# A change to a kernel

A Trainium2 kernel in raw Bass. Each change is traced through the code before it is run; then its result is given, and at the end why.

## The inputs

From the reference program:

~~~python
kernel_name = 'mk_conv_preact_d4_conv_nchw1024_r4_f8f649'
~~~

The reference program's inputs, by name, type and shape:

~~~text
x: float32 [32, 256, 14, 14]
L0_conv_w1: float32 [8, 64, 256, 1, 1]
L0_conv_w2: float32 [8, 64, 64, 3, 3]
L0_conv_w3: float32 [8, 256, 64, 1, 1]
L0_conv_r1_w: float32 [256, 8]
L0_conv_r1_b: float32 [8]
L0_conv_r2_w: float32 [64, 8]
L0_conv_r2_b: float32 [8]
L0_conv_r3_w: float32 [64, 8]
L0_conv_r3_b: float32 [8]
L0_conv_bn1_g: float32 [64]
L0_conv_bn1_b: float32 [64]
L0_conv_bn1_m: float32 [64]
L0_conv_bn1_v: float32 [64]
L0_conv_bn2_g: float32 [64]
L0_conv_bn2_b: float32 [64]
L0_conv_bn2_m: float32 [64]
L0_conv_bn2_v: float32 [64]
L0_conv_bn3_g: float32 [256]
L0_conv_bn3_b: float32 [256]
L0_conv_bn3_m: float32 [256]
L0_conv_bn3_v: float32 [256]
L1_conv_in_proj_w: float32 [768, 256]
L1_conv_in_proj_b: float32 [768]
L1_conv_dw_w: float32 [256, 1, 3]
L1_conv_dw_b: float32 [256]
L1_conv_dbc_w: float32 [34, 256]
L1_conv_dbc_b: float32 [34]
L1_conv_A_log: float32 [2, 8]
L1_conv_Dparam: float32 [2]
L1_conv_mobius: float32 [2, 4]
L1_conv_out_proj_w: float32 [256, 256]
L1_conv_out_proj_b: float32 [256]
L2_conv_conv1_w: float32 [64, 256]
L2_conv_conv1_b: float32 [64]
L2_conv_bn1_g: float32 [64]
L2_conv_bn1_b: float32 [64]
L2_conv_bn1_m: float32 [64]
L2_conv_bn1_v: float32 [64]
L2_conv_off_w: float32 [18, 64, 3, 3]
L2_conv_off_b: float32 [18]
L2_conv_dconv_w: float32 [64, 64, 3, 3]
L2_conv_dconv_b: float32 [64]
L2_conv_bn2_g: float32 [64]
L2_conv_bn2_b: float32 [64]
L2_conv_bn2_m: float32 [64]
L2_conv_bn2_v: float32 [64]
L2_conv_conv2_w: float32 [256, 64]
L2_conv_conv2_b: float32 [256]
L2_conv_bn3_g: float32 [256]
L2_conv_bn3_b: float32 [256]
L2_conv_bn3_m: float32 [256]
L2_conv_bn3_v: float32 [256]
L3_conv_w1: float32 [64, 256, 1, 1]
L3_conv_w2: float32 [64, 64, 3, 3]
L3_conv_w3: float32 [256, 64, 1, 1]
L3_conv_g1: float32 [64]
L3_conv_b1: float32 [64]
L3_conv_m1: float32 [64]
L3_conv_v1: float32 [64]
L3_conv_g2: float32 [64]
L3_conv_b2: float32 [64]
L3_conv_m2: float32 [64]
L3_conv_v2: float32 [64]
L3_conv_g3: float32 [256]
L3_conv_b3: float32 [256]
L3_conv_m3: float32 [256]
L3_conv_v3: float32 [256]
~~~

## The kernel

This version passes the check below. Parts that the changes do not touch are left out, as marked.

~~~python
from contextlib import ExitStack
import concourse.bass as bass
from concourse import mybir
ALU = mybir.AluOpType
ACT = mybir.ActivationFunctionType
AX = mybir.AxisListType
F32 = mybir.dt.float32
BATCH, CH, HW = 32, 256, 14
N = HW * HW
G = 2
GROUPS = BATCH // G
CC = CH // 128
W = G * N
MID = 64
EXPERTS = 8
TAPS = 9
HEADS, STATE = 2, 8
HD = CH // HEADS
DBC = 1 + 2 * STATE
HT = N // 2
HR = HW // 2
# ... lines 22 to 26 left out
PAD = HW + 2
XD = HD + DBC
# ... lines 29 to 31 left out
STAGES = 4
(BN_A1, BN_A2, BN_A3, BN_C1, BN_C2, BN_C3, BN_D1, BN_D2, BN_D3) = (0, 1, 2, 4, 5, 6, 8, 9, 10)
NBN = 12
ROW_A, ROW_D, ROW_MOB = 0, HEADS * STATE, HEADS * STATE + HEADS
ROW_BC = ROW_MOB + 4 * HEADS
ROW_R = [ROW_BC + EXPERTS * i for i in range(3)]
ROW_DBC = ROW_BC + 3 * EXPERTS
ROW_OFF = ROW_DBC + HEADS * DBC
ROWS = ROW_OFF + 2 * TAPS
def shape_constants():
# ... lines 42 to 47 left out
    tt = np.arange(CHUNK)
# ... lines 49 to 82 left out
    for parts in (parts98, parts128, parts_scan):
        where, at, cols = {}, 0, []
# ... lines 85 to 93 left out
    def __init__(self, sem, per=1):
        self.sem, self.per = sem, per
    def count(self, g, k=None):
        return g * self.per + (self.per if k is None else k)
class Chain:
    def __init__(self, sem, per):
        self.sem, self.per, self.at = sem, per, 0
# ... lines 101 to 103 left out
    def count(self, g, back=0):
        return g * self.per + self.at - back
    def end(self, what):
        assert self.at == self.per, (what, self.at, self.per)
        self.at = 0
class Banks:
    def __init__(self, tiles, filled, drained, fills):
        assert fills % len(tiles) == 0
        self.tiles, self.nb, self.per = tiles, len(tiles), fills // len(tiles)
        self.sems = filled, drained
    def tile(self, f):
        return self.tiles[f % self.nb]
    def filled(self, f):
        return self.sems[0][f % self.nb]
    def drained(self, f):
        return self.sems[1][f % self.nb]
    def empty(self, g, f):
# ... lines 121 to 127 stand in the diff
def step_order(stages):
    return sorted(((i + 1) / STEPS[s], -s, i) for s in stages for i in range(STEPS[s]))
# ... lines 130 to 142 left out
def build(nc, a, out, at98, at128, at_scan):
    ctx = ExitStack()
    with ctx:
        def sb(name, shape):
            return ctx.enter_context(nc.sbuf_tensor(name, shape, F32))
# ... lines 148 to 150 left out
        c128 = sb("c128", [128, a["c128"].shape[1]])
        bnp = sb("bnp", [128, 5, NBN])
# ... lines 153 to 159 stand in the diff
        w1 = sb("w1", [128, EXPERTS, CC * MID])
        w2 = sb("w2", [128, EXPERTS, 6 * MID])
# ... lines 162 to 165 left out
        cvec = sb("cvec", [128, 16])
        dbcw = sb("dbcw", [128, CC, HEADS, DBC])
# ... lines 168 to 178 stand in the diff
            if len(dims) == 2:
                v = v.rearrange("p (x y) -> p x y", x=dims[0])
# ... lines 181 to 187 left out
        Y = [sb(f"y{s}", [128, CC, G, N]) for s in range(STAGES)]
# ... lines 189 to 195 left out
        ve = [sb(f"ve{s}", [128, 4]) for s in range(STAGES)]
        rs = [sb(f"rs{s}", [128, 4]) for s in range(STAGES)]
# ... lines 198 to 202 left out
        a_w1 = sb("a_w1", [128, G, CC, MID])
        a_w2 = sb("a_w2", [128, G, 6, MID])
        a_w3 = sb("a_w3", [128, G, 128])
        a_pad = sb("a_pad", [128, G, PAD, PAD])
        a_sum = sb("a_sum", [128, 2, G])
        a_mean = sb("a_mean", [128, 2, G])
        a_h2 = sb("a_h2", [128, G, N])
# ... lines 210 to 214 left out
        b_xf = sb("b_xf", [128, CC, G, N])
# ... lines 216 to 253 left out
        b_De = sb("b_De", [HT, HEADS, CHUNK])
        PM = sb("b_pm", [HT, 2, HEADS, N])
# ... lines 256 to 262 stand in the diff
        c_te = c_df[:, :, :].rearrange("p (t b k d) v -> p t b k d v", t=2, b=G, k=TAPS)
# ... lines 264 to 274 stand in the diff
        s_w = c_wt[0:HT, 0, 0].rearrange("p k y x -> p (k y x)")[:, 0:1568].rearrange("p (v n) -> p v n", n=N)
        c_scan = c_wt[0:HT, 0, 1].rearrange("p k y x -> p (k y x)")[:, 0:a["c_scan"].shape[1]]
        S = c_wt[0:HT, 1, 0].rearrange("p k y x -> p (k y x)")[:, 0:HEADS * N].rearrange("p (h n) -> p h n", h=HEADS)
        s_half = sb("s_half", [128, Q8])
        s_m = sb("s_m", [128, HEADS, 4])
        bn_r = sb("bn_r", [128, NBN])
# ... lines 281 to 285 left out
        A = banks("a", [0], 9)
        B = banks("b", [2, 3, 4], 30)
        C = banks("c", [5], 7)
        CT = banks("ct", [6, 7], 26)
        D = banks("d", [1], 6)
        def sig(name, per=1):
# ... lines 292 to 300 left out
        rstd = [sig(f"rstd{s}") for s in range(STAGES)]
        normed = [sig(f"normed{s}", 4) for s in range(STAGES)]
        pads_zero = sem("pads_zero")
# ... lines 304 to 307 left out
        setup_s = sem("setup_s")
# ... lines 309 to 335 left out
        c_wt_v = sig("c_wt_by_vector", 2)
        c_wt_p = sig("c_wt_by_pool", 2)
        d_h1 = sig("d_h1_written")
        d_h2_ok = sig("d_h2_written")
# ... lines 340 to 342 left out
            return v[g] if isinstance(g, int) else v[bass.ds(g, 1)].rearrange("o p b n -> (o p) b n")
        def bilinear(tt, t, b):
# ... lines 345 to 350 stand in the diff
        loads = [(c98[:, :], a["c98"]), (c128[:, :], a["c128"]), (c_scan, a["c_scan"]), (bnp[:, :, :], a["bnp"]), (rows[:, :], a["rows"]),
                 (w1[:, :, :], a["w1"]), (r1[:, :, :], a["r1"]), (r23[:, :, :], a["r23"]),
                 (w2[:, :, :], a["w2"]), (w3[:, :, :], a["w3"]), (inw[:, :, :, :], a["inw"]), (cvec[:, :], a["cvec"]),
                 (dbcw[:, :, :, :], a["dbcw"]), (outw[:, :, :, :], a["outw"]), (c1w[:, :, :], a["c1w"]),
                 (offw[:, :, :], a["offw"]), (dcw[:, :], a["dcw"]), (c2w[:, :], a["c2w"]), (d1w[:, :, :], a["d1w"]),
                 (d2w[:, :, :], a["d2w"]), (d3w[:, :], a["d3w"])]
        ALL_IN = 16 * len(loads)
        @block.sync
        def _(sp):
            for dst, src in loads:
                sp.dma_start(dst, src).then_inc(consts_in, 16)
# ... lines 362 to 380 left out
        def _(pe):
            def mm(o, l, r, start=True, stop=True):
                return nc.tensor.matmul(o, l, r, start=start, stop=stop)
            def group_mean(s, g, bank, f, rhs, ready):
                pe.wait_ge(ready.sem, ready.count(g))
                pe.wait_ge(bank.drained(f), bank.empty(g, f))
                t = bank.tile(f)
                mm(t[:, 0:4], k128("group"), rhs).then_inc(bank.filled(f), 1)
            def route(g, bank, f, mean, ws, b0):
                pe.wait_ge(bank.drained(f), bank.empty(g, f))
                t = bank.tile(f)
                for b in range(G):
                    o = t[:, b * EXPERTS:(b + 1) * EXPERTS]
                    for j, w in enumerate(ws):
                        m = mean[j][:, b:b + 1]
# ... lines 396 to 405 stand in the diff
                    group_mean(0, g, A, 0, mv[0][:, :, 0], stats[0])
                if i == 2:
                    group_mean(0, g, A, 1, dq[0][:, :], spread[0])
                if i == 3:
                    pe.wait_ge(a_md_ok.sem, a_md_ok.count(g))
                    route(g, A, 2, [a_md[:, 2 * c:2 * c + 2] for c in range(CC)],
                          [r1[:, c, :] for c in range(CC)], ROW_R[0])
                if i == 5:
# ... lines 414 to 425 stand in the diff
                if i == 8:
# ... lines 427 to 437 stand in the diff
                if i == 10:
                    pe.wait_ge(a_mix.sem, a_mix.count(g, 3))
                    pe.wait_ge(A.drained(5), A.full(g, 5))
                    for m in range(CC):
                        pe.wait_ge(A.drained(7 + m), A.empty(g, 7 + m))
                        t = A.tile(7 + m)
# ... lines 444 to 446 left out
                        last.then_inc(A.filled(7 + m), 1)
            def stage1(i, g):
# ... lines 449 to 452 left out
                if i == 4:
                    pe.wait_ge(normed[1].sem, normed[1].count(g))
                    for m in range(6):
                        pe.wait_ge(B.drained(2 + m), B.empty(g, 2 + m))
# ... lines 457 to 460 left out
                if i == 6:
                    pe.wait_ge(b_xf_ok.sem, b_xf_ok.count(g))
                    for k, (tt, b) in enumerate([(tt, b) for tt in range(2) for b in range(G)]):
                        pe.wait_ge(B.drained(8 + k), B.empty(g, 8 + k))
                        t = B.tile(8 + k)
# ... lines 466 to 476 stand in the diff
                    pe.wait_ge(B.drained(10), B.full(g, 10))
                    pe.wait_ge(B.drained(11), B.full(g, 11))
                    for k, (tt, b) in enumerate([(tt, b) for tt in range(2) for b in range(G)]):
                        pe.wait_ge(B.drained(12 + k), B.empty(g, 12 + k))
# ... lines 481 to 486 left out
                if i == 9:
                    pe.wait_ge(b_rd.sem, b_rd.count(g))
                    pe.wait_ge(B.drained(16), B.empty(g, 16))
# ... lines 490 to 493 left out
                    for b in range(G):
                        pe.wait_ge(B.drained(17 + b), B.empty(g, 17 + b))
# ... lines 496 to 503 left out
                    for k in range(2):
                        pe.wait_ge(B.drained(19 + k), B.empty(g, 19 + k))
# ... lines 506 to 509 left out
                if i == 10:
                    pe.wait_ge(b_cr_ok.sem, b_cr_ok.count(g))
                    for b in range(G):
                        pe.wait_ge(B.drained(21 + b), B.empty(g, 21 + b))
# ... lines 514 to 532 left out
                if i == 12:
# ... lines 534 to 537 left out
                    for tt in range(2):
                        pe.wait_ge(B.drained(24 + tt), B.empty(g, 24 + tt))
# ... lines 540 to 548 left out
                if i == 13:
                    pe.wait_ge(B.drained(24), B.full(g, 24))
                    pe.wait_ge(B.drained(25), B.full(g, 25))
                    for h in range(HEADS):
                        pe.wait_ge(B.drained(26 + h), B.empty(g, 26 + h))
# ... lines 554 to 559 left out
                if i == 15:
                    pe.wait_ge(b_y2_ok.sem, b_y2_ok.count(g))
                    for m in range(CC):
                        pe.wait_ge(B.drained(28 + m), B.empty(g, 28 + m))
# ... lines 564 to 567 left out
            def stage2(i, g):
                if i == 1:
                    group_mean(2, g, C, 0, mv[2][:, :, 0], stats[2])
                if i == 2:
                    group_mean(2, g, C, 1, dq[2][:, :], spread[2])
# ... lines 573 to 582 stand in the diff
                    t = C.tile(3)
                    for tt in range(2):
                        for b in range(G):
                            o = t[0:HS, (2 * tt + b) * 2 * TAPS:(2 * tt + b + 1) * 2 * TAPS]
                            for j in range(6):
                                at = (b * PAD + 2 * (j // 3) + HR * tt) * PAD + j % 3
                                mm(o, c_flat[:, at:at + HS], offw[:, j, :], start=(j == 0), stop=False)
                            last = mm(o, ones[0:1, 0:HS], rows[0:1, ROW_OFF:ROW_OFF + 2 * TAPS], start=False)
                    last.then_inc(C.filled(3), 1)
                if i == 5:
                    for k in range(8):
                        tt, b, h = k // 4, k // 2 % 2, k % 2
# ... lines 595 to 607 stand in the diff
                            for n in range(2):
                                src = c_wt[:, n, b, tap, HR * m:HR * (m + 1), :].rearrange("p y x -> p (y x)")
# ... lines 610 to 644 stand in the diff
                if i == 2:
                    group_mean(3, g, D, 1, dq[3][:, :], spread[3])
# ... lines 647 to 669 stand in the diff
            pe.wait_ge(setup, 1)
# ... lines 671 to 679 left out
        def _(act):
            def fn(o, i, f, **kw):
                return nc.scalar.activation(o, i, f, **kw)
            def halves(g, bank, f, pad, j, sums=None):
                act.wait_ge(bank.filled(f), bank.full(g, f))
                t = bank.tile(f)
# ... lines 686 to 695 stand in the diff
                    act.wait_ge(A.filled(f), A.full(g, f))
                    t = A.tile(f)
                    fn(a_e[:, :], t[:, 0:G * EXPERTS], ACT.Tanh, scale=0.5).then_inc(A.drained(f), 1)
                if i == 3:
                    half_tanh(2)
                if i == 5:
                    halves(g, A, 3, a_pad, BN_A1, a_sum[:, 0, :])
                if i == 6:
                    half_tanh(4)
                if i == 8:
# ... lines 706 to 716 stand in the diff
                if i == 10:
                    for m in range(CC):
                        act.wait_ge(A.drained(7 + m), A.full(g, 7 + m))
                        fn(a_u[:, m, :], a_t[:, m, :], ACT.Relu, bias=bn_b[:, BN_A3 + m:BN_A3 + m + 1])\
                            .then_inc(a_u_ok.sem, 1)
            def stage1(i, g):
                if i == 4:
                    for m in range(6):
# ... lines 725 to 730 left out
                        fn(o, t[:, 0:W].rearrange("p (b n) -> p b n", b=G), ACT.Silu,
                                     bias=cvec[:, m:m + 1]).then_inc(B.drained(2 + m), 1)
                if i == 5:
                    act.wait_ge(B.drained(6), B.full(g, 6))
                    act.wait_ge(B.drained(7), B.full(g, 7))
                    fn(b_gate[:, :, :], b_gate[:, :, :], ACT.Silu).then_inc(b_gate_ok.sem, 1)
                    act.wait_ge(b_dw.sem, b_dw.count(g))
                    fn(b_xf[:, :, :, :], b_xf[:, :, :, :], ACT.Silu).then_inc(b_xf_ok.sem, 1)
                if i in (6, 7):
                    f, dst = ((8, XT), (12, XP))[i - 6]
                    for k in (0, 2):
                        act.wait_ge(B.filled(f + k), B.full(g, f + k))
                        t = B.tile(f + k)
                        fn(dst[:, k // 2, k % 2, :, :],
                                     t[0:HT, 0:HEADS * XD].rearrange("p (h x) -> p h x", h=HEADS), ACT.Copy).then_inc(B.drained(f + k), 1)
                if i == 8:
# ... lines 747 to 750 left out
                    fn(b_ab[:, :].unsqueeze(2), x, ACT.Abs, scale=LOG2E).then_inc(b_abs.sem, 1)
                    act.wait_ge(b_u_ok.sem, b_u_ok.count(g))
                    fn(b_ln[:, :], b_u[:, :], ACT.Ln).then_inc(b_l.sem, 1)
                if i == 9:
                    for b in range(G):
                        act.wait_ge(B.filled(17 + b), B.full(g, 17 + b))
                        t = B.tile(17 + b)
                        fn(RE[:, 2 * b:2 * b + 2, :].rearrange("p h n -> p (h n)"), t[0:CS, 0:W], ACT.Exp,
                                     scale=-1.0).then_inc(B.drained(17 + b), 1)
                    act.wait_ge(B.drained(16), B.full(g, 16))
                    fn(EE[:, :, :, :], AD[:, :, :, :], ACT.Exp, scale=-1.0).then_inc(b_ee.sem, 1)
                if i == 11:
                    act.wait_ge(B.filled(23), B.full(g, 23))
                    t = B.tile(23)
                    fn(US[:, :, :].rearrange("p j d -> p (j d)"), t[0:CS, 0:4 * HD], ACT.Copy).then_inc(B.drained(23), 1)
                if i == 12:
                    act.wait_ge(B.filled(24), B.full(g, 24))
                    t = B.tile(24)
                    fn(YT[:, 0, :, :, 0:HD].rearrange("p b h d -> p (b h) d"),
                                 t[0:HT, 0:4 * HD].rearrange("p (j d) -> p j d", d=HD), ACT.Copy).then_inc(B.drained(24), 1)
                if i == 15:
                    for m in range(CC):
                        act.wait_ge(B.filled(28 + m), B.full(g, 28 + m))
                        t = B.tile(28 + m)
                        fn(b_o[:, m, :], t[:, 0:W], ACT.Silu, bias=cvec[:, 14 + m:15 + m]).then_inc(B.drained(28 + m), 1)
            def scale_shift(s, g):
                act.wait_ge(norm_shift[s].sem, norm_shift[s].count(g))
                for c in range(CC):
                    for b in range(G):
                        j = 2 * c + b
                        fn(Y[s][:, c, b, :], X[s][:, c, b, :], ACT.Identity, scale=rs[s][:, j:j + 1],
                           bias=gs[s][:, j:j + 1]).then_inc(normed[s].sem, 1)
            def stage2(i, g):
                if i == 3:
# ... lines 785 to 792 stand in the diff
                    fn(c_ab[:, :, :], c_df[:, :, :], ACT.Abs).then_inc(c_ab_ok.sem, 1)
                    act.wait_ge(c_ab_ok.sem, c_ab_ok.count(g))
                    fn(c_df[:, :, :], c_ab[:, :, :], ACT.Relu,
                       bias=1.0, scale=-1.0).then_inc(c_te_ok.sem, 1)
                if i == 5:
                    for k in range(0, 8, 2):
                        act.wait_ge(CT.filled(k), CT.full(g, k))
                        t = CT.tile(k)
# ... lines 801 to 816 stand in the diff
                        j = BN_C3 + m
                        fn(c_o[:, m, :], t[:, 0:W], ACT.Relu, scale=bn_s[:, j:j + 1],
                                     bias=bn_b[:, j:j + 1]).then_inc(C.drained(5 + m), 1)
            def stage3(i, g):
                if i == 3:
# ... lines 822 to 832 stand in the diff
                        act.wait_ge(D.filled(4 + m), D.full(g, 4 + m))
                        t = D.tile(4 + m)
                        fn(d_sq3[:, m, :], t[:, 0:W], ACT.Square, bias=1.0).then_inc(D.drained(4 + m), 1)
            act.wait_ge(setup_r, 1)
            fn(b_A[:, :], rowb[:, ROW_A:ROW_A + HEADS * STATE], ACT.Exp).then_inc(setup_a, 1)
            act.wait_ge(setup, 2)
            act.wait_ge(pads_zero, NZERO)
            for_rounds(act, [stage0, stage1, stage2, stage3])
        @block.gpsimd
        def _(pool):
            def tt(o, x, y, op):
                return nc.gpsimd.tensor_tensor(out=o, in0=x, in1=y, op=op)
# ... lines 845 to 851 stand in the diff
                    ins.then_inc(x_done[s].sem, 1)
            def stage0(i, g):
                rstd_of(0, i, g, A)
# ... lines 855 to 860 left out
            def stage1(i, g):
                rstd_of(1, i, g, B)
                if i == 8:
                    pool.wait_ge(b_abs.sem, b_abs.count(g))
                    tt(b_ex[:, :], s_half[0:HT, :], b_ab[:, :], ALU.pow).then_inc(b_e.sem, 1)
# ... lines 866 to 893 left out
            def stage2(i, g):
                rstd_of(2, i, g, C)
                if i == 6:
                    pool.wait_ge(c_te_ok.sem, c_te_ok.count(g))
                    for t in range(2):
                        bilinear(tt, t, 1).then_inc(c_wt_p.sem, 1)
                if i == 11:
                    pool.wait_ge(x_done[4].sem, x_done[4].count(g, 0))
                    for m in range(CC):
                        pool.wait_ge(C.drained(5 + m), C.full(g, 5 + m))
                        add_input(3, g, m, c_o[:, m, :], X[2][:, m, :, :])
# ... lines 905 to 918 stand in the diff
            for_rounds(pool, [stage0, stage1, stage2, stage3])
        @block.vector
        def _(v):
            def tt(o, x, y, op):
                return nc.vector.tensor_tensor(out=o, in0=x, in1=y, op=op)
            def ts(o, x, s1, s2, op0, op1=None):
                if op1 is None:
                    return nc.vector.tensor_scalar(o, x, s1, None, op0)
                return nc.vector.tensor_scalar(o, x, s1, s2, op0, op1)
# ... lines 928 to 930 left out
            def norm(s, i, g, bank, ready):
                ch = chains[s]
                if i == 0:
# ... lines 934 to 938 left out
                    tt(mv[s][:, :, 1], st[s][:, :, 2], st[s][:, :, 5], ALU.add).then_inc(ch.sem, ch.step())
                    tt(mv[s][:, :, 0], st[s][:, :, 1], st[s][:, :, 4], ALU.add).then_inc(stats[s].sem, 1)
                if i == 1:
# ... lines 942 to 950 left out
                    tt(ve[s][:, :], dd[s][:, :, 0], dd[s][:, :, 1], ALU.add).then_inc(ch.sem, ch.step())
# ... lines 952 to 954 left out
                if i == 2:
                    v.wait_ge(bank.filled(1), bank.full(g, 1))
                    t = bank.tile(1)
                    ts(ve[s][:, :], t[:, 0:4], GN_EPS, None, ALU.add).then_inc(bank.drained(1), 1)
                if i == 3 and s >= 2:
                    v.wait_ge(rstd[s].sem, rstd[s].count(g))
                    stt(gs[s][:, :], gm[s][:, :], -1.0, rs[s][:, :], ALU.mult, ALU.mult)\
                        .then_inc(norm_shift[s].sem, 1)
                elif i == 3:
                    v.wait_ge(rstd[s].sem, rstd[s].count(g))
# ... lines 965 to 1013 left out
            def stage1(i, g):
# ... lines 1015 to 1085 left out
                if i == 10:
# ... lines 1087 to 1106 left out
                    tt(MC3[:, :, :].rearrange("p (r h) t -> p r (h t)", h=HEADS),
                              MC2[:, :, :].rearrange("p (r h) t -> p r (h t)", h=HEADS),
                              b_De[:, :, :].rearrange("p h t -> p (h t)").unsqueeze(1)
                              .to_broadcast([HT, 4, HEADS * CHUNK]), ALU.add).then_inc(ch.sem, ch.step())
# ... lines 1111 to 1122 left out
                if i == 12:
                    v.wait_ge(B.filled(25), B.full(g, 25))
                    t = B.tile(25)
                    nc.vector.tensor_copy(YT[:, 1, :, :, 0:HD].rearrange("p b h d -> p (b h) d"),
                                                   t[0:HT, 0:4 * HD].rearrange("p (j d) -> p j d", d=HD)).then_inc(B.drained(25), 1)
                if i == 13:
                    v.wait_ge(b_gate_ok.sem, b_gate_ok.count(g))
                    for h in range(HEADS):
                        v.wait_ge(B.filled(26 + h), B.full(g, 26 + h))
                        t = B.tile(26 + h)
                        tt(b_y1[:, h, :], b_gate[:, h, :], t[:, 0:W], ALU.mult).then_inc(B.drained(26 + h), 1)
            def stage2(i, g):
                norm(2, i, g, C, x_done[2])
                if i == 4:
                    v.wait_ge(C.filled(3), C.full(g, 3))
                    t = C.tile(3)
                    J = 2 * TAPS
                    tt(c_py[:, :, :].rearrange("p (m b) j -> p m b j", b=G),
                                 t[0:HS, 0:4 * J].rearrange("p (m b j) -> p m b j", m=2, b=G),
                                 k128("grid")[0:HS].rearrange("p (m j) -> p m j", m=2).unsqueeze(2)
                                 .to_broadcast([HS, 2, G, J]), ALU.add).then_inc(C.drained(3), 1)
                    v.wait_ge(C.drained(3), C.full(g, 3))
                    tt(c_df[:, :, :], c_py[:, :, :].rearrange("p q j -> p (q j)").unsqueeze(2)
                       .to_broadcast([HS, 4 * J, HW]),
                       k128("iota14")[0:HS].unsqueeze(1).to_broadcast([HS, 4 * J, HW]), ALU.subtract).then_inc(c_df_ok.sem, 1)
                if i == 5:
                    for k in range(1, 8, 2):
                        v.wait_ge(CT.filled(k), CT.full(g, k))
                        t = CT.tile(k)
                        w = TAPS * MID // 2
                        nc.vector.tensor_copy(c_z[:, k // 4, k // 2 % 2, w:2 * w], t[0:HT, 0:w]).then_inc(CT.drained(k), 1)
                if i == 6:
                    v.wait_ge(c_te_ok.sem, c_te_ok.count(g))
# ... lines 1156 to 1180 stand in the diff
                        v.wait_ge(D.drained(4 + m), D.full(g, 4 + m))
                        j = BN_D3 + m
                        stt(d_t[:, m, :], d_sq3[:, m, :], bn_s[:, j:j + 1],
                                   Y[3][:, m].rearrange("p b n -> p (b n)"), ALU.mult, ALU.add).then_inc(ch.sem, ch.step())
                        v.wait_ge(ch.sem, ch.count(g))
                        ins = stt(OUT[:, m].rearrange("p b n -> p (b n)"), d_t[:, m, :], bn_b[:, j:j + 1],
# ... lines 1187 to 1194 left out
            ts(bn_t[:, :], bnp[:, 3, :], BN_EPS, None, ALU.add).then_inc(setup_p, 1)
# ... lines 1196 to 1199 left out
            v.wait_ge(setup_s, 1)
# ... lines 1201 to 1209 left out
            ts(s_a[:, 6:8], s_a[:, 2:4], 0.001, None, ALU.max).then_inc(setup_p, 1)
            v.wait_ge(setup_s, 2)
# ... lines 1212 to 1258 left out
def kernel(**inputs):
# ... lines 1260 to 1263 left out
    def halves(x):
        return np.concatenate([x, x], 0)
# ... lines 1266 to 1273 left out
    def bn_columns(names):
        cols = np.zeros((128, NBN), np.float32)
# ... lines 1276 to 1290 left out
    arrays = {
# ... lines 1292 to 1302 left out
        "inw": chan(f["L1_conv_in_proj_w"].T).reshape(128, CC, 6, 128),
        "cvec": np.concatenate([f["L1_conv_in_proj_b"].reshape(6, 128).T, chan(f["L1_conv_dw_w"]).reshape(128, 6),
                                f["L1_conv_dw_b"].reshape(CC, 128).T, f["L1_conv_out_proj_b"].reshape(CC, 128).T], 1),
        "dbcw": chan(f["L1_conv_dbc_w"].T).reshape(128, CC, HEADS, DBC),
# ... lines 1307 to 1317 stand in the diff
    for name, x in arrays.items():
        arrays[name] = x = np.ascontiguousarray(x)
        args[name] = nc.dram_tensor(f"in_{name}", x.shape, F32, kind="ExternalInput").ap()
    out = nc.dram_tensor("out_0", (BATCH, CH, N), F32, kind="ExternalOutput").ap()
# ... lines 1322 to 1324 left out
~~~

## The check

Each version is built for the chip and then run in the instruction-level simulator with its race detector on. The run must end, and the outputs must be finite and agree with the reference within bounds. A version can fail by a data race, a semaphore race, a deadlock, NaN or inf, wrong values, a read of memory that it has not written, or a refusal by the build. The simulator fills memory that was never written with NaN and refuses most reads of bytes that still belong to an earlier tile.

## Change 1, to the kernel above

~~~diff
--- before.py
+++ after.py
@@ -121,7 +121,7 @@
         return g * self.per + f // self.nb
     def full(self, g, f):
         return self.empty(g, f) + 1
-UNITS = [range(0, 5), range(5, 9), range(9, 14), range(14, 18)]
+UNITS = [range(0, 3), range(3, 5), range(5, 7), range(7, 9)]
 STEPS = (11, 16, 12, 7)
 VECTOR_STEPS = (57, 26, 8, 10)
 NZERO = 7
@@ -153,7 +153,7 @@
         bn_s = sb("bn_s", [128, NBN])
         bn_b = sb("bn_b", [128, NBN])
         bn_t = sb("bn_t", [128, NBN])
-        half = sb("half", [128, NBN])
+        root = sb("root", [128, NBN])
         rows = sb("rows", [1, ROWS])
         ones = sb("ones", [1, 128])
         rowb = sb("rowb", [128, ROW_BC])
@@ -168,11 +168,11 @@
         outw = sb("outw", [128, CC, 2, 128])
         c1w = sb("c1w", [128, CC, MID])
         offw = sb("offw", [128, 6, 2 * TAPS])
-        dcw = sb("dcw", [MID, TAPS * MID])
-        c2w = sb("c2w", [MID, CH])
+        dcw = sb("dcw", [128, TAPS * MID])
+        c2w = sb("c2w", [128, CH])
         d1w = sb("d1w", [128, CC, MID])
         d2w = sb("d2w", [128, 6, MID])
-        d3w = sb("d3w", [MID, CH])
+        d3w = sb("d3w", [128, CH])
         def k98(name, *dims):
             lo, hi = (at98 if name in at98 else at_scan)[name]
             v = (c98 if name in at98 else c_scan)[:, lo:hi]
@@ -256,7 +256,7 @@
         PT = sb("b_pt", [HT, 2, HEADS, N])
         c_flat = sb("c_pad", [128, G * PAD * PAD + PAD])
         c_pad = c_flat[:, 0:G * PAD * PAD].rearrange("p (b y x) -> p b y x", b=G, y=PAD)
-        c_h = sb("c_h", [MID, G, N])
+        c_h = sb("c_h", [128, N])
         c_py = sb("c_py", [HS, 4, 2 * TAPS])
         c_df = sb("c_df", [HS, 4 * 2 * TAPS, HW])
         c_ab = c_df
@@ -264,11 +264,11 @@
         c_wt = sb("c_wt", [HS, 2, G, TAPS, HW, HW])
         c_wm = [sb(f"c_wm{j}", [HT, 2, N]) for j in range(2)]
         c_z = sb("c_z", [HT, 2, G, TAPS * MID])
-        c_v = sb("c_v", [MID, W])
+        c_v = sb("c_v", [128, N])
         c_o = sb("c_o", [128, CC, W])
-        d_sq = sb("d_sq", [MID, W])
+        d_sq = sb("d_sq", [128, N])
         d_pad = sb("d_pad", [128, G, PAD, PAD])
-        d_sq2 = d_h2 = sb("d_h2", [MID, W])
+        d_sq2 = d_h2 = sb("d_h2", [128, N])
         d_sq3 = OUT[:, :, :, :].rearrange("p c b n -> p c (b n)")
         d_t = d_sq3
         s_a = sb("s_a", [128, 16])
@@ -345,6 +345,8 @@
             te = c_te[:, t, b]
             return tt(c_wt[:, t, b], te[:, :, 0, :].unsqueeze(3).to_broadcast([HS, TAPS, HW, HW]),
                       te[:, :, 1, :].unsqueeze(2).to_broadcast([HS, TAPS, HW, HW]), ALU.mult)
+        def half(b):
+            return slice(b * MID, (b + 1) * MID)
         def in_rows(t):
             return t[0:HT, 0:4 * HS].rearrange("p (r x) -> p r x", x=PAD)[:, :, 0:HW]
         block = ctx.enter_context(nc.Block())
@@ -396,10 +398,21 @@
                         mm(o, m.to_broadcast([m.shape[0], 128]), w, start=(j == 0), stop=False)
                     last = mm(o, ones[0:1, :], rows[0:1, b0:b0 + EXPERTS], start=False)
                 last.then_inc(bank.filled(f), 1)
-            def conv3x3(o, wt, pad):
+            def conv3x3(t, wt, pad):
                 for j in range(6):
                     dy, dx = 2 * (j // 3), j % 3
-                    last = mm(o, wt(j), pad(dy, dx), start=(j == 0), stop=(j == 5))
+                    for b in range(G):
+                        last = mm(t[half(b), 0:N], wt(b, j), pad[:, b, dy:dy + HW, dx:dx + HW],
+                                  start=(j == 0), stop=(j == 5))
+                return last
+            def conv1x1(t, wt, y):
+                for c in range(CC):
+                    for b in range(G):
+                        last = mm(t[half(b), 0:N], wt(b, c), y[:, c, b, :], start=(c == 0), stop=(c == CC - 1))
+                return last
+            def expand(t, w, m, y):
+                for b in range(G):
+                    last = mm(t[:, b * N:(b + 1) * N], w[half(b), m * 128:(m + 1) * 128], y[half(b), :])
                 return last
             def stage0(i, g):
                 if i == 1:
@@ -414,12 +427,7 @@
                     pe.wait_ge(a_mix.sem, a_mix.count(g, 1))
                     pe.wait_ge(normed[0].sem, normed[0].count(g))
                     pe.wait_ge(A.drained(3), A.empty(g, 3))
-                    t = A.tile(3)
-                    for b in range(G):
-                        for c in range(CC):
-                            last = mm(t[0:MID, b * N:(b + 1) * N], a_w1[:, b, c, :], Y[0][:, c, b, :],
-                                      start=(c == 0), stop=(c == CC - 1))
-                    last.then_inc(A.filled(3), 1)
+                    conv1x1(A.tile(3), lambda b, c: a_w1[:, b, c, :], Y[0]).then_inc(A.filled(3), 1)
                 if i == 6:
                     pe.wait_ge(a_mn.sem, a_mn.count(g, 1))
                     route(g, A, 4, [a_mean[0:MID, 0, :]], [r23[:, 0, :]], ROW_R[1])
@@ -427,11 +435,7 @@
                     pe.wait_ge(a_mix.sem, a_mix.count(g, 2))
                     pe.wait_ge(A.drained(3), A.full(g, 3))
                     pe.wait_ge(A.drained(5), A.empty(g, 5))
-                    t = A.tile(5)
-                    for b in range(G):
-                        last = conv3x3(t[0:MID, b * N:(b + 1) * N], lambda j: a_w2[:, b, j, :],
-                                       lambda dy, dx: a_pad[:, b, dy:dy + HW, dx:dx + HW])
-                    last.then_inc(A.filled(5), 1)
+                    conv3x3(A.tile(5), lambda b, j: a_w2[:, b, j, :], a_pad).then_inc(A.filled(5), 1)
                 if i == 9:
                     pe.wait_ge(a_mn.sem, a_mn.count(g, 2))
                     route(g, A, 6, [a_mean[0:MID, 1, :]], [r23[:, 1, :]], ROW_R[2])
@@ -466,11 +470,11 @@
                         cols = slice(tt * HT, (tt + 1) * HT)
                         for h in range(HEADS):
                             nc.tensor.transpose(t[0:HT, h * XD:h * XD + HD], b_xf[:, h, b, cols], ident)
-                            o = t[0:HT, h * XD + HD:(h + 1) * XD]
-                            for c in range(CC):
-                                mm(o, b_xf[:, c, b, cols], dbcw[:, c, h, :], start=(c == 0), stop=False)
-                            last = mm(o, ones[0:1, 0:HT],
-                                      rows[0:1, ROW_DBC + h * DBC:ROW_DBC + (h + 1) * DBC], start=False)
+                        o = t[0:HT, 0:HEADS * XD].rearrange("p (h x) -> p h x", h=HEADS)[:, :, HD:XD]
+                        for c in range(CC):
+                            mm(o, b_xf[:, c, b, cols], dbcw[:, c, :, :], start=(c == 0), stop=False)
+                        last = mm(o, ones[0:1, 0:HT], rows[0:1, ROW_DBC:ROW_DBC + HEADS * DBC]
+                                  .rearrange("p (h x) -> p h x", h=HEADS), start=False)
                         last.then_inc(B.filled(8 + k), 1)
                 if i == 7:
                     pe.wait_ge(B.drained(9), B.full(g, 9))
@@ -573,10 +577,7 @@
                 if i == 3:
                     pe.wait_ge(normed[2].sem, normed[2].count(g))
                     pe.wait_ge(C.drained(2), C.empty(g, 2))
-                    t = C.tile(2)
-                    for c in range(CC):
-                        last = mm(t[0:MID, 0:W], c1w[:, c, :], Y[2][:, c, :, :], start=(c == 0), stop=(c == CC - 1))
-                    last.then_inc(C.filled(2), 1)
+                    conv1x1(C.tile(2), lambda b, c: c1w[:, c, :], Y[2]).then_inc(C.filled(2), 1)
                 if i == 4:
                     pe.wait_ge(C.drained(2), C.full(g, 2))
                     pe.wait_ge(C.drained(3), C.empty(g, 3))
@@ -595,13 +596,12 @@
                         pe.wait_ge(CT.drained(k), CT.empty(g, k))
                         t = CT.tile(k)
                         w = TAPS * MID // 2
-                        last = mm(t[0:HT, 0:w], c_h[:, b, tt * HT:(tt + 1) * HT],
-                                  dcw[:, h * w:(h + 1) * w])
+                        last = mm(t[0:HT, 0:w], c_h[half(b), tt * HT:(tt + 1) * HT],
+                                  dcw[half(b), h * w:(h + 1) * w])
                         last.then_inc(CT.filled(k), 1)
                 if i in (7, 8, 9, 10):
-                    units = UNITS[i - 7]
                     def turn(k):
-                        b, tap = k // TAPS, k % TAPS
+                        b, tap = k % G, k // G
                         pe.wait_ge(CT.drained(8 + k), CT.empty(g, 8 + k))
                         t = CT.tile(8 + k)
                         for m in range(2):
@@ -610,35 +610,35 @@
                                 last = nc.tensor.transpose(t[0:HT, (2 * m + n) * HS:(2 * m + n + 1) * HS], src,
                                                            ident[0:HS, 0:HS])
                         last.then_inc(CT.filled(8 + k), 1)
-                    def add(k):
-                        b, tap = k // TAPS, k % TAPS
-                        pe.wait_ge(CT.drained(8 + k), CT.full(g, 8 + k))
+                    def add(tap):
+                        for b in range(G):
+                            pe.wait_ge(CT.drained(8 + G * tap + b), CT.full(g, 8 + G * tap + b))
                         t = C.tile(4)
                         for m in range(2):
-                            last = mm(t[0:MID, b * N:(b + 1) * N], c_z[:, m, b, tap * MID:(tap + 1) * MID],
-                                      c_wm[k % 2][:, m, :], start=(tap == 0 and m == 0), stop=(tap == TAPS - 1 and m == 1))
+                            for b in range(G):
+                                last = mm(t[half(b), 0:N], c_z[:, m, b, tap * MID:(tap + 1) * MID],
+                                          c_wm[b][:, m, :], start=(tap == 0 and m == 0),
+                                          stop=(tap == TAPS - 1 and m == 1))
                         return last
-                    if i == 7:
-                        pe.wait_ge(CT.drained(6), CT.full(g, 6))
-                        pe.wait_ge(CT.drained(7), CT.full(g, 7))
-                        pe.wait_ge(C.drained(4), C.empty(g, 4))
-                    for k in units:
-                        if k in (0, TAPS):
-                            if k == 0:
-                                pe.wait_ge(c_wt_v.sem, c_wt_v.count(g))
-                            else:
-                                pe.wait_ge(c_wt_p.sem, c_wt_p.count(g))
-                        turn(k)
-                        if k:
-                            add(k - 1)
+                    for tap in UNITS[i - 7]:
+                        if tap == 0:
+                            pe.wait_ge(CT.drained(6), CT.full(g, 6))
+                            pe.wait_ge(CT.drained(7), CT.full(g, 7))
+                            pe.wait_ge(C.drained(4), C.empty(g, 4))
+                            pe.wait_ge(c_wt_v.sem, c_wt_v.count(g))
+                            pe.wait_ge(c_wt_p.sem, c_wt_p.count(g))
+                        else:
+                            add(tap - 1)
+                        for b in range(G):
+                            turn(G * tap + b)
                     if i == 10:
-                        add(17).then_inc(C.filled(4), 1)
+                        add(TAPS - 1).then_inc(C.filled(4), 1)
                 if i == 11:
                     pe.wait_ge(C.drained(4), C.full(g, 4))
                     for m in range(CC):
                         pe.wait_ge(C.drained(5 + m), C.empty(g, 5 + m))
                         t = C.tile(5 + m)
-                        mm(t[:, 0:W], c2w[:, m * 128:(m + 1) * 128], c_v[:, :]).then_inc(C.filled(5 + m), 1)
+                        expand(t, c2w, m, c_v).then_inc(C.filled(5 + m), 1)
             def stage3(i, g):
                 if i == 1:
                     group_mean(3, g, D, 0, mv[3][:, :, 0], stats[3])
@@ -647,23 +647,17 @@
                 if i == 3:
                     pe.wait_ge(normed[3].sem, normed[3].count(g))
                     pe.wait_ge(D.drained(2), D.empty(g, 2))
-                    t = D.tile(2)
-                    for c in range(CC):
-                        last = mm(t[0:MID, 0:W], d1w[:, c, :], Y[3][:, c, :, :], start=(c == 0), stop=(c == CC - 1))
-                    last.then_inc(D.filled(2), 1)
+                    conv1x1(D.tile(2), lambda b, c: d1w[:, c, :], Y[3]).then_inc(D.filled(2), 1)
                 if i == 4:
                     pe.wait_ge(d_h1.sem, d_h1.count(g))
                     pe.wait_ge(D.drained(3), D.empty(g, 3))
-                    t = D.tile(3)
-                    last = conv3x3(t[0:MID, 0:W], lambda j: d2w[:, j, :],
-                                   lambda dy, dx: d_pad[:, :, dy:dy + HW, dx:dx + HW])
-                    last.then_inc(D.filled(3), 1)
+                    conv3x3(D.tile(3), lambda b, j: d2w[:, j, :], d_pad).then_inc(D.filled(3), 1)
                 if i == 6:
                     pe.wait_ge(d_h2_ok.sem, d_h2_ok.count(g))
                     for m in range(CC):
                         pe.wait_ge(D.drained(4 + m), D.empty(g, 4 + m))
                         t = D.tile(4 + m)
-                        mm(t[:, 0:W], d3w[:, m * 128:(m + 1) * 128], d_h2[:, :]).then_inc(D.filled(4 + m), 1)
+                        expand(t, d3w, m, d_h2).then_inc(D.filled(4 + m), 1)
             pe.wait_ge(consts_in, ALL_IN)
             pe.wait_ge(pads_zero, 1)
             mm(ps[0][:, 0:ROW_BC], ones[0:1, :], rows[0:1, 0:ROW_BC]).then_inc(setup_pe, 1)
@@ -686,10 +680,10 @@
                 for b in range(G):
                     for h in range(2):
                         part, r0 = slice(h * MID, (h + 1) * MID), 1 - h
-                        src = t[0:MID, b * N:(b + 1) * N].rearrange("p (y x) -> p y x", x=HW)
+                        src = t[half(b), 0:N].rearrange("p (y x) -> p y x", x=HW)
                         kw = {} if sums is None or h else {"accum_out": sums[0:MID, b:b + 1]}
-                        last = fn(pad[part, b, r0:r0 + HW, 1:1 + HW], src, ACT.Relu, scale=bn_s[0:MID, j:j + 1],
-                                  bias=bn_b[0:MID, j:j + 1], **kw)
+                        last = fn(pad[part, b, r0:r0 + HW, 1:1 + HW], src, ACT.Relu, scale=bn_s[half(b), j:j + 1],
+                                  bias=bn_b[half(b), j:j + 1], **kw)
                 last.then_inc(bank.drained(f), 1)
             def stage0(i, g):
                 def half_tanh(f):
@@ -706,11 +700,11 @@
                     act.wait_ge(A.filled(5), A.full(g, 5))
                     t = A.tile(5)
                     for b in range(G):
-                        fn(a_h2[0:MID, b, :], t[0:MID, b * N:(b + 1) * N], ACT.Relu,
-                           scale=bn_s[0:MID, BN_A2:BN_A2 + 1], bias=bn_b[0:MID, BN_A2:BN_A2 + 1],
+                        fn(a_h2[0:MID, b, :], t[half(b), 0:N], ACT.Relu,
+                           scale=bn_s[half(b), BN_A2:BN_A2 + 1], bias=bn_b[half(b), BN_A2:BN_A2 + 1],
                            accum_out=a_sum[0:MID, 1, b:b + 1])
-                    last = fn(a_h2[MID:128, :, :].rearrange("p b n -> p (b n)"), t[0:MID, 0:W], ACT.Relu,
-                              scale=bn_s[0:MID, BN_A2:BN_A2 + 1], bias=bn_b[0:MID, BN_A2:BN_A2 + 1])
+                        last = fn(a_h2[MID:128, b, :], t[half(b), 0:N], ACT.Relu,
+                                  scale=bn_s[half(b), BN_A2:BN_A2 + 1], bias=bn_b[half(b), BN_A2:BN_A2 + 1])
                     last.then_inc(A.drained(5), 1)
                 if i == 9:
                     half_tanh(6)
@@ -785,8 +779,7 @@
                     scale_shift(2, g)
                     act.wait_ge(C.filled(2), C.full(g, 2))
                     t = C.tile(2)
-                    fn(c_h[:, :, :].rearrange("p b n -> p (b n)"), t[0:MID, 0:W], ACT.Relu,
-                       scale=bn_s[0:MID, BN_C1:BN_C1 + 1], bias=bn_b[0:MID, BN_C1:BN_C1 + 1])
+                    fn(c_h[:, :], t[:, 0:N], ACT.Relu, scale=bn_s[:, BN_C1:BN_C1 + 1], bias=bn_b[:, BN_C1:BN_C1 + 1])
                     halves(g, C, 2, c_pad, BN_C1)
                 if i == 4:
                     act.wait_ge(c_df_ok.sem, c_df_ok.count(g))
@@ -801,16 +794,16 @@
                         w = TAPS * MID // 2
                         fn(c_z[:, k // 4, k // 2 % 2, 0:w], t[0:HT, 0:w], ACT.Copy).then_inc(CT.drained(k), 1)
                 if i in (7, 8, 9, 10):
-                    for k in (k for k in UNITS[i - 7] if k % 3 < 2):
+                    for k in (G * tap for tap in UNITS[i - 7]):
                         act.wait_ge(CT.filled(8 + k), CT.full(g, 8 + k))
                         t = CT.tile(8 + k)
-                        fn(c_wm[k % 2][:, :, :].rearrange("p m (y x) -> p (m y) x", x=HW), in_rows(t),
+                        fn(c_wm[k % G][:, :, :].rearrange("p m (y x) -> p (m y) x", x=HW), in_rows(t),
                                       ACT.Copy).then_inc(CT.drained(8 + k), 1)
                 if i == 11:
                     act.wait_ge(C.filled(4), C.full(g, 4))
                     t = C.tile(4)
-                    fn(c_v[:, :], t[0:MID, 0:W], ACT.Identity, scale=bn_s[0:MID, BN_C2:BN_C2 + 1],
-                                 bias=bn_b[0:MID, BN_C2:BN_C2 + 1]).then_inc(C.drained(4), 1)
+                    fn(c_v[:, :], t[:, 0:N], ACT.Identity, scale=bn_s[:, BN_C2:BN_C2 + 1],
+                       bias=bn_b[:, BN_C2:BN_C2 + 1]).then_inc(C.drained(4), 1)
                     for m in range(CC):
                         act.wait_ge(C.filled(5 + m), C.full(g, 5 + m))
                         t = C.tile(5 + m)
@@ -822,11 +815,11 @@
                     scale_shift(3, g)
                     act.wait_ge(D.filled(2), D.full(g, 2))
                     t = D.tile(2)
-                    fn(d_sq[:, :], t[0:MID, 0:W], ACT.Square, bias=1.0).then_inc(D.drained(2), 1)
+                    fn(d_sq[:, :], t[:, 0:N], ACT.Square, bias=1.0).then_inc(D.drained(2), 1)
                 if i == 5:
                     act.wait_ge(D.filled(3), D.full(g, 3))
                     t = D.tile(3)
-                    fn(d_sq2[:, :], t[0:MID, 0:W], ACT.Square, bias=1.0).then_inc(D.drained(3), 1)
+                    fn(d_sq2[:, :], t[:, 0:N], ACT.Square, bias=1.0).then_inc(D.drained(3), 1)
                 if i == 6:
                     act.wait_ge(out_stored.sem, out_stored.count(g, 0))
                     for m in range(CC):
@@ -845,7 +838,7 @@
             def rstd_of(s, i, g, bank):
                 if i == 2:
                     pool.wait_ge(bank.drained(1), bank.full(g, 1))
-                    tt(rs[s][:, :], ve[s][:, :], half[:, 0:4], ALU.pow).then_inc(rstd[s].sem, 1)
+                    tt(rs[s][:, :], ve[s][:, :], root[:, 0:4], ALU.pow).then_inc(rstd[s].sem, 1)
             def add_input(s, g, m, x, y):
                 ins = tt(X[s][:, m, :, :].rearrange("p b n -> p (b n)"), x, y.rearrange("p b n -> p (b n)"), ALU.add)
                 if m == CC - 1:
@@ -905,14 +898,14 @@
             def stage3(i, g):
                 rstd_of(3, i, g, D)
             nc.gpsimd.memset(ones[:, :], 1.0).then_inc(pads_zero, 1)
-            nc.gpsimd.memset(half[:, :], -0.5).then_inc(pads_zero, 1)
+            nc.gpsimd.memset(root[:, :], -0.5).then_inc(pads_zero, 1)
             nc.gpsimd.memset(s_half[:, :], 0.5).then_inc(pads_zero, 1)
             for t in (a_pad[:, :, :, :], c_flat[:, :], d_pad[:, :, :, :]):
                 nc.gpsimd.memset(t, 0.0).then_inc(pads_zero, 1)
             nc.gpsimd.memset(b_xc[:, :, :, :], 0.0).then_inc(pads_zero, 1)
             pool.wait_ge(pads_zero, NZERO)
             pool.wait_ge(setup_p, 1)
-            tt(bn_r[:, :], bn_t[:, :], half[:, :], ALU.pow).then_inc(setup_s, 1)
+            tt(bn_r[:, :], bn_t[:, :], root[:, :], ALU.pow).then_inc(setup_s, 1)
             pool.wait_ge(setup_p, 2)
             tt(s_a[:, 8:10], s_a[:, 6:8], s_half[:, 0:2], ALU.pow).then_inc(setup_s, 1)
             pool.wait_ge(setup, 2)
@@ -1156,25 +1149,27 @@
                     for t in range(2):
                         bilinear(tt, t, 0).then_inc(c_wt_v.sem, 1)
                 if i in (7, 8, 9, 10):
-                    for k in (k for k in UNITS[i - 7] if k % 3 == 2):
+                    for k in (G * tap + 1 for tap in UNITS[i - 7]):
                         v.wait_ge(CT.filled(8 + k), CT.full(g, 8 + k))
                         t = CT.tile(8 + k)
-                        nc.vector.tensor_copy(c_wm[k % 2][:, :, :].rearrange("p m (y x) -> p (m y) x", x=HW),
+                        nc.vector.tensor_copy(c_wm[k % G][:, :, :].rearrange("p m (y x) -> p (m y) x", x=HW),
                                                          in_rows(t)).then_inc(CT.drained(8 + k), 1)
             def stage3(i, g):
                 ch = chains[3]
                 norm(3, i, g, D, x_done[3])
                 if i == 3:
                     v.wait_ge(D.drained(2), D.full(g, 2))
-                    for h in range(2):
-                        part, r0 = slice(h * MID, (h + 1) * MID), 1 - h
-                        last = ts(d_pad[part, :, r0:r0 + HW, 1:1 + HW],
-                                  d_sq[:, :].rearrange("p (b y x) -> p b y x", b=G, x=HW),
-                                  bn_s[0:MID, BN_D1:BN_D1 + 1], bn_b[0:MID, BN_D1:BN_D1 + 1], ALU.mult, ALU.add)
+                    for b in range(G):
+                        for h in range(2):
+                            part, r0 = slice(h * MID, (h + 1) * MID), 1 - h
+                            last = ts(d_pad[part, b, r0:r0 + HW, 1:1 + HW],
+                                      d_sq[half(b), :].rearrange("p (y x) -> p y x", x=HW),
+                                      bn_s[half(b), BN_D1:BN_D1 + 1], bn_b[half(b), BN_D1:BN_D1 + 1],
+                                      ALU.mult, ALU.add)
                     last.then_inc(d_h1.sem, 1)
                 if i == 5:
                     v.wait_ge(D.drained(3), D.full(g, 3))
-                    ts(d_h2[:, :], d_sq2[:, :], bn_s[0:MID, BN_D2:BN_D2 + 1], bn_b[0:MID, BN_D2:BN_D2 + 1],
+                    ts(d_h2[:, :], d_sq2[:, :], bn_s[:, BN_D2:BN_D2 + 1], bn_b[:, BN_D2:BN_D2 + 1],
                        ALU.mult, ALU.add).then_inc(d_h2_ok.sem, 1)
                 if i == 6:
                     for m in range(CC):
@@ -1307,11 +1302,11 @@
         "outw": chan(f["L1_conv_out_proj_w"].T).reshape(128, CC, 2, 128),
         "c1w": chan(f["L2_conv_conv1_w"].T),
         "offw": taps(f["L2_conv_off_w"]),
-        "dcw": f["L2_conv_dconv_w"].reshape(MID, MID, TAPS).transpose(1, 2, 0).reshape(MID, TAPS * MID),
-        "c2w": f["L2_conv_conv2_w"].T,
+        "dcw": halves(f["L2_conv_dconv_w"].reshape(MID, MID, TAPS).transpose(1, 2, 0).reshape(MID, TAPS * MID)),
+        "c2w": halves(f["L2_conv_conv2_w"].T),
         "d1w": chan(f["L3_conv_w1"].reshape(MID, CH).T),
         "d2w": taps(f["L3_conv_w2"]),
-        "d3w": f["L3_conv_w3"].reshape(CH, MID).T,
+        "d3w": halves(f["L3_conv_w3"].reshape(CH, MID).T),
     }
     nc = bacc.Bacc("TRN2", target_bir_lowering=False, num_devices=1)
     args = {}
~~~

### Trace

1. Hunks in order.
- `UNITS`: ranges over 18 turns become ranges over 9 taps.
- `half` tensor renamed `root`; a function `half(b)` gives partitions 0:64 or 64:128.
- `dcw`, `c2w`, `d3w`: 64 to 128 partitions. `c_h`, `c_v`, `d_sq`, `d_h2`: [64, 392] to [128, 196].
- PE: `conv3x3` and `conv1x1` put batch b on partition half b, and `expand` reads it there. They touch A fills 3, 5; C fills 2, 5, 6; D fills 2 to 5.
- DBC matmuls: both heads in one strided output of B fills 8 to 11.
- Deformable conv: turn k is tap k//2, batch k%2; `add` takes both batches of a tap, C fill 4.
- ACT and Vector readers: `t[half(b), 0:N]`, `bn_s[half(b)]`. The c_wm copies split even/odd.
- Pool: `root`. Host: `halves(...)` for three weights.

2. Names and space. `rstd_of`, the memset and the setup `pow` all use `root`, written by the memset that `pads_zero` counts. NZERO stays 7 and the seven memsets are all printed. Per-partition bytes of `dcw`, `c2w` and `d3w` are unchanged, while the four activations fall from 1568 to 784. Space shrinks.

3. Interleaved groups in `conv1x1`. Trips: (c0,b0) start into partitions 0-63, columns 0:196; (c0,b1) start into 64-127; (c1,b0), (c1,b1) accumulate. Does the second start erase the first's written bits? The Trainium skill's PSUM page makes the clear cover the bank times the 32-partition quadrants written: quadrants 0,1 against 2,3. They do not meet. `conv3x3` has j=0..5 with the same split: last trip j=5,b=1 stops, and PE completes in order, so one increment covers both. K=128, M=64 and output starts 0 and 64 are column tiles, which may share a bank.

4. DBC. XD=128+17=145. Transposes write columns 0:128 and 145:273; the view `[:, :, HD:XD]` names 128:145 and 273:290. The weight `dbcw[:, c, :, :]` is [128,2,17] and the bias view is [1,2,17], h-major as before. The start at c=0 clears bits of the bank, not data; the transposes no longer need them. c=1 and bias add where c=0 set the bits. 290 floats fit a bank, and the values match the old ones.

5. Turn and add counts. CT has 26 fills on two banks, 13 each. Fill 8+k: even k on bank 6, odd on bank 7. Turn 0 waits `empty` = 13g+4, which ACT's fills 0,2,4,6 supply. Turn 1 waits 13g+4 on bank 7, which Vector's 1,3,5,7 supply. Turn 17 is fill 25, empty 13g+12, full 13g+13. Taps: 3+2+2+2 = 9. ACT takes k=0,2,...,16 and Vector 1,3,...,17: all 18 drained once, each bank's drain semaphore stepped by one engine.

6. Can `c_wm[0]` be overwritten while `add` reads it? PE order: turns 0,1; add(0), turns 2,3; add(1), turns 4,5; finally turns 16,17, add(8). ACT's copy of k=2 waits `filled` of fill 10, incremented by turn 2, issued after add(0). Matmuls complete in program order, so add(0) has finished. Vector's copy of k=3 is the same. add(tap) waits drained of both 8+2tap and 9+2tap. Next round's k=0 copy follows add(8) likewise.

7. Accumulation in C fill 4: tap 0, m=0, b=0 starts on quadrants 0,1; b=1 on 2,3; 18 matmuls per half follow without start, and the stop is tap 8, m=1. `c_z[:, m, b, ...]` is [98,64] and `c_wm[b][:, m, :]` [98,196]. All C fills are bank 5, and fill 5 waits later in the same PE stream, so nothing cuts the group.

8. Does the earlier `c_wt_p` wait close a cycle? PE now needs it at step 7 instead of step 9. Pool writes it at stage2 i=6 after `c_te_ok`, from ACT's i=4, which needs `c_df_ok`. None of these needs step 7. Overwriting `c_wt` next round: Vector has seen turn 17 filled at its step 10, and Pool has seen `C.drained(5 + m)` at i=11. Both follow all turns. The omitted `for_rounds` is unchanged, and 6 precedes 7 in `step_order`.

9. The dcw matmuls: `c_h[half(b), ...]` and `dcw[half(b), ...]` both start at 0 or 64, K=64, M=98. k=0 and 2 share bank 6 with different row halves, but k=2 waits drained of fill 0. `c_h[:, :]` is written from `t[:, 0:N]` whole, before `halves(g, C, 2, ...)` increments drained.

10. `expand`: b=0 uses rows 0-63 and writes all partitions, columns 0:196; b=1 uses rows 64-127, columns 196:392 of the same bank, with no wait between. Is that a bank conflict? The skill says different row tiles of one tiling mode may not write one bank at once, and the hardware can raise PSUM_COLLISION. On silicon this is a real hazard. The bytes are disjoint and both accesses are on one in-order engine; whether the simulator models concurrent row tiles is not shown. Starting b=1 clears b=0's bits only, and nothing accumulates later. Values are right: `c2w` halves are equal, `c_v` half b is batch b. This stays open as the main risk.

11. ACT readers. `halves`: b=1,h=0 reads partitions 64-127, writes `pad[0:64, 1, ...]`, scale and bias at 64. Widths match and starts are legal. `accum_out` remains on `sums[0:MID]`. Stage0 i=8: b=0 gives lower and upper copies of h2, then b=1; the last one increments drained. Four writes cover `a_h2`.

12. The scale columns. Do `bn_s[64:128]` hold the 64-channel values? `bnp` comes from `bn_columns`, which starts at zeros [128, NBN]; lines 1276-1290 are left out. A memory read is never unwritten, since the DMA fills all 128 rows. If the upper half were zero, batch 1 would be wrong in A, C and D. `halves(x)` existed before this change with its uses unprinted, which fits duplicated columns but does not prove them.

13. Stage 3. `d_sq` [128,196] is written whole after D.filled(2). Vector's four `ts` read `d_sq[half(b), :]` with pointer scalars on the same start partition, one tensor input, so no two-quadrant pair. They cover batches 0,1 and pad halves 0,1, then `d_h1` increments once. Overwrite of `d_sq` next round needs D.filled(2), after PE waited `d_h1`. `d_h2` in place is elementwise, complete overlap; its next write follows D.filled(3), after `expand` read it.

14. Host shapes: `halves` gives dcw [128,576], c2w and d3w [128,256], matching the tiles.

15. Weighing: all semaphore counts, groups and hand-overs close. Two risks remain, the row-tile pair of `expand` in one bank (B) and the unseen BN duplication (F). The riskiest new access, `c_wm[b]`, closes by `last.then_inc(CT.filled(8 + k), 1)` issued after `add(tap - 1)`. A pass is the likelier forecast.

Verdict before the run: it passes the check (chance of passing: 74 in 100).

### Result

The version failed with a data race.

~~~text
PsumBankConflict: PSUM bank conflict (core 0): PE WRITE(ps5) and the earlier PE WRITE(ps5) both use PSUM bank 5, partitions 0-31, and nothing orders them: the earlier instruction is PE instruction #470 and engine PE is only synchronized with PE instructions through #469. PSUM collision: two Tensor Engine matmuls from different row tiles (stationary operands at SBUF partitions 0 and 64, tiling mode 64x128) write the same PSUM bank quadrant (partitions 0-127 and 0-127) without ordering. The PE array runs different row tiles of one tiling mode concurrently; on trn2 this is NRT error 1004 (PSUM_COLLISION) at 4 or more fp32 columns per matmul and silently wrong sums at 1-2 columns.
Prior Instruction I-833 :  PE Matmult wait:S[c_drained5]>=5 out=[dt.float32@ps5_set:[[512, 128], [1, 196]]] in=[dt.float32@c_v_set:[[196, 64], [1, 196]], dt.float32@c2w_set:[[256, 64], [1, 128]]] start_tensor_calc=True stop_tensor_calc=True tile_size=(64, 128) tile_position=(0, 0) 
Current Instruction I-834 :  PE Matmult out=[dt.float32@ps5_set+196:[[512, 128], [1, 196]]] in=[dt.float32@c_v_set+12544:[[196, 64], [1, 196]], dt.float32@c2w_set+16384:[[256, 64], [1, 128]]] start_tensor_calc=True stop_tensor_calc=True tile_size=(64, 128) tile_position=(64, 0)  update:S[c_filled5]++1
~~~

## Trying a fix

Step 10 found this fault: `expand` issues I-833 and I-834 from row tiles (0, 0) and (64, 0) into ps5, with nothing ordering #470 before the next write. PE needs a wait on the first matmul's completion. Stage 3 calls `expand` on D's bank and needs the same.

~~~diff
--- before.py
+++ after.py
@@ -338,4 +338,6 @@
         d_h1 = sig("d_h1_written")
         d_h2_ok = sig("d_h2_written")
+        c_first = sig("c_first_batch", CC)
+        d_first = sig("d_first_batch", CC)
         xsrc = a["x"]
         def pair(t, g, c):
@@ -411,8 +413,8 @@
                         last = mm(t[half(b), 0:N], wt(b, c), y[:, c, b, :], start=(c == 0), stop=(c == CC - 1))
                 return last
-            def expand(t, w, m, y):
-                for b in range(G):
-                    last = mm(t[:, b * N:(b + 1) * N], w[half(b), m * 128:(m + 1) * 128], y[half(b), :])
-                return last
+            def expand(t, w, m, y, first, g):
+                mm(t[:, 0:N], w[half(0), m * 128:(m + 1) * 128], y[half(0), :]).then_inc(first.sem, 1)
+                pe.wait_ge(first.sem, first.count(g, m + 1))
+                return mm(t[:, N:W], w[half(1), m * 128:(m + 1) * 128], y[half(1), :])
             def stage0(i, g):
                 if i == 1:
@@ -639,5 +641,5 @@
                         pe.wait_ge(C.drained(5 + m), C.empty(g, 5 + m))
                         t = C.tile(5 + m)
-                        expand(t, c2w, m, c_v).then_inc(C.filled(5 + m), 1)
+                        expand(t, c2w, m, c_v, c_first, g).then_inc(C.filled(5 + m), 1)
             def stage3(i, g):
                 if i == 1:
@@ -658,5 +660,5 @@
                         pe.wait_ge(D.drained(4 + m), D.empty(g, 4 + m))
                         t = D.tile(4 + m)
-                        expand(t, d3w, m, d_h2).then_inc(D.filled(4 + m), 1)
+                        expand(t, d3w, m, d_h2, d_first, g).then_inc(D.filled(4 + m), 1)
             pe.wait_ge(consts_in, ALL_IN)
             pe.wait_ge(pads_zero, 1)
~~~

Each first-batch matmul now completes before the other row tile starts. Every round adds CC increments to each new semaphore, and the waits ask for 2g+1 and 2g+2, so the counts match and no cycle forms. Two more semaphores are used, and the total is not printed. The larger risk is a fault hidden so far: `bn_s[64:128]` rests on the left-out body of `bn_columns`, likely duplicated. A pass is expected. Chance of passing: 82 in 100.

The patched version passed the check.

The run confirms that completion waits between the two matmuls of `expand` clear the report. The message named only ps5, the bank of C; the call in stage 3 issues the same pair into the bank of D, and it got the same wait. The patched version was not run on a chip. The patch cures the fault and keeps the layout by batch halves. It gives up the overlap of the two row tiles and takes two semaphores. The wait for `d_first` was not tested alone. The forecast's doubt about `bn_s[64:128]` rested on left-out lines; the values agree with the reference.

## Why change 1 failed

The deciding rule is in both the message and the Trainium skill's PSUM page: different row tiles may not write one bank × quadrant at the same time. The array runs them concurrently, and neither queue order nor disjoint columns separates them. Before the change, one K=64 matmul of 392 columns covered both batches, hence one row tile. The fault is real on a chip: the page gives error 1004 at 4 or more fp32 columns, and here there are 196.

The trace in hindsight. Step 10 found the exact pair and cited the right rule, then left it open: "both accesses are on one in-order engine; whether the simulator models concurrent row tiles is not shown". Program order was allowed to weigh against a rule that speaks precisely of TensorE against TensorE.

Step 15 then ranked this below a pass and named `c_wm[b]` as the riskiest access; the riskiest was `expand`.

Step 7 miscounts: each half gets 9 taps times 2 values of `m`, 18 matmuls with the starting one, so 17 follow without start. The group is still sound. Steps 3 and 9 hold. `conv1x1` and `conv3x3` use full K with outputs on separate partition halves, and the `dcw` matmuls that share a CT bank are separated by a drain wait. The second risk, in step 12, is not a fault: the patched version still reads `bn_s[half(b)]` and its outputs agree with the reference.

To carry over. When a change puts the operands of successive matmuls on different partition halves, list the row tile, bank and quadrants of each output. Two writes from different row tiles of one tiling mode into one bank × quadrant must be ordered by completion, for example by a direct wait, an explicit drain, or through the drain of a reader that waited for the first. This holds whatever columns they use and although they share a queue.
